# A change to a kernel

A Trainium2 kernel in Tile. Each change is traced through the code before it is run; then its result is given, and at the end why.

## The inputs

The reference program's inputs, by name, type and shape:

~~~text
L0_attn_a_x: float32 [8, 512, 256]
L0_attn_a_Win: float32 [256, 512]
L0_attn_a_bin_: float32 [512]
L0_attn_a_Bp: float32 [512, 16]
L0_attn_a_Cp: float32 [16, 512]
L0_attn_a_Dp: float32 [512]
L0_attn_a_Wout: float32 [512, 256]
L0_attn_a_bout: float32 [256]
L0_attn_b_Wqkv: float32 [768, 256]
L0_attn_b_Wout: float32 [256, 256]
L0_ffn_router_w: float32 [16, 256]
L0_ffn_bias: float32 [16]
L0_ffn_gate_w: float32 [16, 256, 256]
L0_ffn_up_w: float32 [16, 256, 256]
L0_ffn_down_w: float32 [16, 256, 256]
L0_ffn_sh_gate_w: float32 [256, 512]
L0_ffn_sh_up_w: float32 [256, 512]
L0_ffn_sh_down_w: float32 [512, 256]
~~~

## The kernel

This version passes the check below. Parts that the changes do not touch are left out, as marked.

~~~python
from contextlib import ExitStack, nullcontext
import numpy as np
import concourse.bass as bass
import concourse.tile as tile
from concourse import mybir
from concourse.masks import make_identity
from concourse._compat import with_exitstack
FP = mybir.dt.float32
AF = mybir.ActivationFunctionType
ALU = mybir.AluOpType
AX = mybir.AxisListType
P = 128
SQ = 32
QUAD = P // SQ
B, T, D = 8, 512, 256
NT = T // P
KD = D // P
# ... lines 18 to 20 left out
H, DK = 16, 16
HG = 4
NO = H * DK // P
VC = DK + 1
E, F = 16, 256
NSH = 2
KF = F // P
EG, TKG, TK = 4, 2, 4
EPG = E // EG
ROUTE_SCALE = 2.5
NTOK = B * T
BLK = P
NBLK = (TK * NTOK - E) // BLK + E
REG = NTOK + BLK
LIKELY = TK * NTOK // BLK + E // 2
NROW = E * REG + BLK
SAME = 4
# ... lines 38 to 44 stand in the diff
U32 = mybir.dt.uint32
EPS = 1e-5
CLIP = 10.0
KB, COLS = 9, 6
HALVED = 1597463007.0
PACE = 2
SENT = 4
# ... lines 52 to 58 stand in the diff
TOP, LOW = float(np.exp(CLIP)), float(np.exp(-CLIP))
BANKS = [((0,), 4 * P), ((3, 1), 4 * P), ((2,), 2 * P)]
@with_exitstack
def tile_hybrid_block(
    ctx: ExitStack,
    tc: tile.TileContext,
    x_in: bass.AP,
    w_in: bass.AP,
    b_in: bass.AP,
    b_proj: bass.AP,
    c_proj_t: bass.AP,
# ... lines 70 to 83 left out
):
    nc = tc.nc
    const = ctx.enter_context(tc.tile_pool(name="const", bufs=1))
    xpool = ctx.enter_context(tc.tile_pool(name="xpool", bufs=3))
    work = ctx.enter_context(tc.tile_pool(name="work", bufs=2))
    small = ctx.enter_context(tc.tile_pool(name="small", bufs=2))
    stage, instead = {}, {}
    def bank(shape, name: str, kind: str = "one"):
        kind = instead.get(kind, kind)
        return stage[kind].tile(shape, FP, tag=kind, name=name)
    def banks_of(**many):
        pools = ExitStack()
        for kind, bufs in many.items():
            stage[kind] = pools.enter_context(
                tc.tile_pool(name=f"ps_{kind}", bufs=bufs, space=bass.MemoryType.PSUM)
            )
        return pools
    dram = ctx.enter_context(tc.tile_pool(name="dram", bufs=1, space=bass.MemoryType.DRAM))
    xg = [dram.tile([NROW, ROW], FP, name=f"xg_{i}") for i in range(2)]
    parts = [[dram.tile([NTOK + BLK, D], FP, name=f"part_{i}_{j}") for j in range(2)] for i in range(2)]
    x_tiles = {}
    def values(name: str):
        return work.tile([P, NT * (H * VC + 32 - VC)], FP, tag="v", name=name)
    def load_x(b: int):
        x_sb = xpool.tile([P, NT, D], FP, tag="x", name=f"x_{b}")
# ... lines 109 to 117 left out
    def load_sum(i: int, b: int, more, queue=nc.sync):
        x_sb = xpool.tile([P, NT, D], FP, tag="x", name=f"x{i}_{b}")
        queue.dma_start(out=more, in_=rows_of(parts[i][1], b))
        queue.dma_start(out=x_sb, in_=rows_of(parts[i][0], b))
        x_tiles[b] = x_sb
        def added():
            for t in range(0, NT, 2):
                rows = x_sb[:, t : t + 2, :]
                tc.keep_in_program_order(nc.vector.tensor_add(rows, rows, more[:, t : t + 2, :]))
                yield
        return added()
# ... lines 129 to 138 left out
    bc_parts = work.tile([P, 3, NI, DS], FP, tag="col", name="bc_parts", bufs=COLS)
# ... lines 140 to 153 left out
    def by_vector(op, *args):
        pending.append(lambda: tc.keep_in_program_order(op(*args)))
# ... lines 156 to 167 left out
    def load_expert(e: int):
        at = e * WEXP
        gu = w_all[:, at : at + 2 * KD * F].rearrange("p (s k f) -> p s k f", k=KD, s=2)
        nc.sync.dma_start(out=gu[:, 0], in_=gate_w[e].rearrange("(p k) f -> p k f", p=P))
        nc.sync.dma_start(out=gu[:, 1], in_=up_w[e].rearrange("(p k) f -> p k f", p=P))
        nc.sync.dma_start(
            out=w_all[:, at + 2 * KD * F : at + WEXP].rearrange("p (k d) -> p k d", k=KF),
            in_=down_w[e].rearrange("(k p) d -> p k d", p=P),
        )
    before = const.tile([P, EG, EG], FP, name="before")
    nc.gpsimd.memset(before, 1.0)
    nc.gpsimd.affine_select(
        out=before,
        in_=before,
        compare_op=ALU.is_gt,
        fill=0.0,
        base=0,
# ... lines 185 to 221 left out
    region = const.tile([P, E], FP, name="region")
    for e in range(E):
        nc.gpsimd.memset(region[:, e : e + 1], float(e * REG))
    steps = const.tile([P, NJ], FP, name="steps")
    nc.gpsimd.iota(steps, [[BLK, NJ]], base=0, channel_multiplier=0, allow_small_or_imprecise_dtypes=True)
    number = const.tile([P, NBLK], FP, name="number")
    nc.gpsimd.iota(number, [[1, NBLK]], base=0, channel_multiplier=0, allow_small_or_imprecise_dtypes=True)
    mine = const.tile([P, E], FP, name="mine")
# ... lines 230 to 236 left out
    cand_j = const.tile([P, CAND], FP, name="cand_j")
# ... lines 238 to 241 left out
    below = const.tile([P, E], FP, name="below")
# ... lines 243 to 261 left out
    class Piece:
        def __init__(self, columns: int, steps):
            self.columns, self.steps = columns, steps
    def behind(*pieces):
        def steps():
            for piece in pieces:
                yield from piece.steps
        return Piece(sum(piece.columns for piece in pieces), steps())
    def beside(*pieces):
        def steps():
            done = dict.fromkeys(range(len(pieces)), 0)
            while done:
                k = min(done, key=lambda k: done[k] / pieces[k].columns)
                step = next(pieces[k].steps, None)
# ... lines 276 to 280 left out
        return Piece(sum(piece.columns for piece in pieces), steps())
# ... lines 282 to 293 left out
    def some(steps, many: int):
        for _ in range(many):
            yield next(steps)
    def issue(piece):
        for _ in piece.steps:
            pass
# ... lines 300 to 303 left out
            dst = work.tile([P, KD, T], FP, tag="kb4", name=f"xT_{tag}", bufs=KB)
# ... lines 305 to 317 left out
    def normed(b: int, tag: str, place, by_vector: bool = False, pinned: bool = False, past=lambda: None):
        keep = tc.keep_in_program_order if pinned else lambda made: made
        x_sb = x_tiles[b]
        stats = small.tile([P, NT, 6], FP, tag="stats", name=f"stats_{tag}")
        mv = small.tile([P, NT, 2], FP, tag="mv", name=f"mv_{tag}")
# ... lines 323 to 326 left out
        rstd = small.tile([P, NT], FP, tag="rstd", name=f"rstd_{tag}")
        if by_vector:
            var = small.tile([P, NT], FP, tag="var", name=f"var_{tag}", bufs=1)
            keep(nc.vector.tensor_scalar(var, mv[:, :, 1], EPS, None, ALU.add))
            bits = small.tile([P, NT], I32, tag="bits", name=f"bits_{tag}", bufs=1)
            keep(nc.vector.tensor_scalar(bits, var.bitcast(I32), 1, None, ALU.logical_shift_right))
            keep(nc.vector.tensor_scalar(rstd.bitcast(I32), bits, -1.0, HALVED, ALU.mult, ALU.add))
            off = small.tile([P, NT], FP, tag="off", name=f"off_{tag}", bufs=1)
            for _ in range(3):
                keep(nc.vector.tensor_mul(off, rstd, rstd))
                keep(nc.vector.scalar_tensor_tensor(off, off, -0.5, var, ALU.mult, ALU.mult))
                keep(nc.vector.scalar_tensor_tensor(rstd, off, 1.5, rstd, ALU.add, ALU.mult))
            yield
        else:
            nc.vector.tensor_scalar(rstd, mv[:, :, 1], EPS, None, ALU.add)
            nc.gpsimd.tensor_tensor(rstd, rstd, neg_half, ALU.pow)
        xn = place()
        for t in range(NT):
            with tc.issue_after(past().ins) if past() is not None else nullcontext():
                keep(
                    nc.vector.tensor_scalar(
                        xn[:, t, :], x_sb[:, t, :], mv[:, t, 0:1], rstd[:, t : t + 1], ALU.subtract, ALU.mult
# ... lines 349 to 351 left out
    def kb4(name: str):
        return work.tile([P, NT, D], FP, tag="kb4", name=name, bufs=KB)
# ... lines 354 to 370 left out
    class Scan:
        mixture, ahead, copies = 0, 1, by_scalar
        early = 0
        norms, scores, choose = (0.08, 0.2, 0.32, 0.4), (0.48, 0.52, 0.61, 0.66), (0.71, 0.97)
        last_rows, last_scores = (0.26, 0.33), (0.43, 0.46)
        def load(self, b: int):
            if b + 1 < B and b > 0:
# ... lines 378 to 380 left out
        def end(self):
            pass
        def project(self, b: int, xnT):
            def steps():
# ... lines 385 to 388 left out
            return xnT, Piece(NT, steps())
        def main(self, b: int, xnT):
            tag = f"s{b}"
            def steps():
                y_sb = []
                for c in range(NI):
# ... lines 395 to 404 left out
                    xi = work.tile([P, T], FP, tag="col", name=f"xi_{tag}_{c}", bufs=COLS)
                    nc.scalar.activation(xi, pz, AF.Sigmoid, bias=bias)
                    nc.vector.scalar_tensor_tensor(xi, pz, bias, xi, ALU.add, ALU.mult)
                    state = work.tile([P, T], FP, tag="col", name=f"state_{tag}_{c}", bufs=COLS)
                    nc.vector.tensor_tensor_scan(state, decay.to_broadcast([P, T]), xi, 0.0, ALU.mult, ALU.add)
                    nc.scalar.mul(xi, xi, d_sb[:, c : c + 1])
                    if c % 2 == 0:
                        y_sb.append(work.tile([P, 2, T], FP, tag="kb4", name=f"y_{tag}_{c}", bufs=KB))
                    nc.vector.scalar_tensor_tensor(
                        y_sb[-1][:, c % 2, :], state, bc_sb[:, c : c + 1], xi, ALU.mult, ALU.add
# ... lines 415 to 417 left out
                yield from add_projection(b, lambda c: y_sb[c // 2][:, c % 2, :], w_out_sb, NI, tag)
            return Piece((KD + 1) * NI * T + NT * NI * D, steps())
    def kept(values, rows: int, n: int, most: int, tag: str):
        sel = small.tile([P, rows, n], FP, tag=f"sel{n}", name=f"sel_{tag}")
        step = min(rows, T // (n * n))
        for r in range(0, rows, step):
            shape = [P, step, n, n]
            v = values[:, r : r + step, :]
            other = v.unsqueeze(2).to_broadcast(shape)
            own = v.unsqueeze(3).to_broadcast(shape)
            gt = work.tile([P, step, n, n], FP, tag="col", name=f"gt_{tag}_{r}", bufs=COLS)
            eq = work.tile([P, step, n, n], FP, tag="col", name=f"eq_{tag}_{r}", bufs=COLS)
            nc.vector.tensor_tensor(gt, other, own, ALU.is_gt)
            nc.vector.tensor_tensor(eq, other, own, ALU.is_equal)
            nc.vector.tensor_mul(eq, eq, before[:, 0:n, 0:n].unsqueeze(1).to_broadcast(shape))
            nc.vector.tensor_add(gt, gt, eq)
            nc.vector.tensor_reduce(sel[:, r : r + step, :], gt, AX.X, ALU.add)
        nc.vector.tensor_scalar(sel, sel, float(most), None, ALU.is_lt)
# ... lines 436 to 442 stand in the diff
            self.held = {}
            self.rest = choices(i, b, self.tag, self.held, b < B - 1)
        def place(self):
            rows = work.tile([P, NT, ROW], FP, tag="rows", name=f"sorted_{self.tag}")
            tc.keep_in_program_order(
                nc.gpsimd.iota(
                    rows[:, :, D + 2 * TK :].bitcast(I32), [[P, NT], [0, SAME]], base=self.b * T, channel_multiplier=1
                )
            )
            self.held["rows"] = rows
            return rows[:, :, 0:D]
        def norm(self, by_vector: bool = False):
            past = (lambda: gained.get(self.b - 1)) if self.i == 0 else lambda: None
            return normed(self.b, self.tag, self.place, by_vector, past=past)
        def scores(self):
            yield from turned(
                lambda: self.held["rows"][:, :, 0:D],
                self.tag,
                lambda xnT: self.held.update(xnT=xnT),
                self.copies,
                past=wide if self.i == 0 and self.b == B - 2 else None,
            )
            yield from logits(self.i, self.b, self.tag, self.held)
    def logits(i: int, b: int, tag: str, held):
# ... lines 467 to 478 left out
        for _ in range(NT):
            yield
        turned_pl = work.tile([P, NT, SQ], FP, tag="col", name=f"logit_{tag}", bufs=COLS)
        nc.vector.transpose(turned_pl, pl)
        pl = turned_pl[:, :, 0:E]
        score = small.tile([P, NT, E], FP, tag="score", name=f"score_{tag}")
        if i == 0:
            nc.scalar.activation(score, pl, AF.Sigmoid)
        else:
            nc.scalar.activation(score, pl, AF.Exp, scale=-1.0)
            nc.vector.tensor_scalar(score, score, 3.0e38, 1.0, ALU.min, ALU.add)
            nc.vector.reciprocal(score, score)
        held["score"] = score
    def choices(i: int, b: int, tag: str, held, paced: bool):
        rows, score = held["rows"], held["score"]
        s = small.tile([P, NT, E], FP, tag="s", name=f"s_{tag}")
        nc.vector.tensor_add(s, score, rb_sb.unsqueeze(1).to_broadcast([P, NT, E]))
        s4 = s.rearrange("p t (g i) -> p (t g) i", i=EPG)
        hi = small.tile([P, NT * EG, 2], FP, tag="hi", name=f"hi_{tag}")
        lo = small.tile([P, NT * EG, 2], FP, tag="lo", name=f"lo_{tag}")
        nc.vector.tensor_tensor(hi, s4[:, :, 0:2], s4[:, :, 2:4], ALU.max)
        nc.vector.tensor_tensor(lo, s4[:, :, 0:2], s4[:, :, 2:4], ALU.min)
        top = small.tile([P, NT * EG, 3], FP, tag="top", name=f"top_{tag}")
# ... lines 502 to 505 left out
        group = small.tile([P, NT, EG], FP, tag="group", name=f"group_{tag}")
# ... lines 507 to 509 left out
        m = gsel.rearrange("p t g -> p (t g)").unsqueeze(2).to_broadcast([P, NT * EG, EPG])
        nc.vector.tensor_mul(s4, s4, m)
        nc.vector.scalar_tensor_tensor(s4, m, -1.0, s4, ALU.add, ALU.add)
        yield
        best = small.tile([P, NT, 8], FP, tag="best", name=f"best_{tag}")
        which = small.tile([P, NT, 8], U32, tag="which", name=f"which_{tag}")
# ... lines 516 to 520 left out
        chosen = rows[:, :, D + TK : D + 2 * TK]
        nc.vector.tensor_copy(chosen, which[:, :, 0:TK])
        shape = [P, NT, TK, E]
        pick = work.tile(shape, FP, tag="col", name=f"pick_{tag}", bufs=COLS)
        nc.vector.tensor_tensor(
            pick,
            chosen.unsqueeze(3).to_broadcast(shape),
            numbers.unsqueeze(1).unsqueeze(1).to_broadcast(shape),
            ALU.is_equal,
        )
        by_expert = pick.rearrange("p t k e -> p t e k")
        sel = small.tile([P, NT, E], FP, tag="sel", name=f"sel_{tag}")
        nc.vector.tensor_reduce(sel, by_expert, AX.X, ALU.add)
        yield
        pr = bank([P, 2, NT, E], f"pr_{tag}")
        flat = sel.rearrange("p t e -> p (t e)")
        with tc.issue_after(wide[-1].ins) if b == B - 2 else nullcontext():
            nc.tensor.matmul(pr[:, 0].rearrange("p t e -> p (t e)"), lhsT=tri, rhs=flat, start=True, stop=True)
            nc.tensor.matmul(pr[:, 1].rearrange("p t e -> p (t e)"), lhsT=ones, rhs=flat, start=True, stop=True)
        row = small.tile([P, NT + 1, E], FP, tag="row", name=f"row_{tag}", bufs=3)
        nc.vector.tensor_copy(row[:, 0, :], counts[i])
# ... lines 542 to 550 stand in the diff
        def of_choices(values, tag: str):
            found = work.tile(shape, FP, tag="col", name=f"found_{tag}", bufs=COLS)
            nc.vector.tensor_mul(
                found,
                pick,
                values.unsqueeze(2).to_broadcast(shape),
            )
            got = small.tile([P, NT, TK], FP, tag="choices", name=f"choices_{tag}")
            nc.vector.tensor_reduce(got, found, AX.X, ALU.add)
            return got
        slots = small.tile([P, NT * TK], U32, tag="slots", name=f"slots_{tag}")
        places = of_choices(where, f"w{tag}").rearrange("p t k -> p (t k)")
        if not paced:
            nc.vector.tensor_copy(slots, places)
        yield
        gain = of_choices(score, f"s{tag}")
        den = small.tile([P, NT], FP, tag="den", name=f"den_{tag}")
        nc.vector.tensor_reduce(den, gain, AX.X, ALU.add)
        nc.vector.tensor_scalar(den, den, 1e-20, None, ALU.add)
        nc.vector.reciprocal(den, den)
        gained[b] = nc.vector.scalar_tensor_tensor(
            rows[:, :, D : D + TK], gain, ROUTE_SCALE, den.unsqueeze(2).to_broadcast([P, NT, TK]), ALU.mult, ALU.mult
        )
        yield
# ... lines 575 to 580 stand in the diff
                free(
                    f"xg{i}",
                    nc.gpsimd.indirect_dma_start(
                        out=xg[i],
                        out_offset=bass.IndirectOffsetOnAxis(ap=slots[:, at : at + 1], axis=0),
                        in_=rows[:, t, :],
                        in_offset=None,
                    ),
                )
                yield
# ... lines 591 to 596 stand in the diff
        nc.vector.tensor_copy(ends, counts[i][0:1, :])
        _, at = nc.values_load_multi_w_load_instructions(
            ends,
            engines=[mybir.EngineType.SP],
            min_val=0,
            max_val=E * REG - BLK,
            skip_runtime_bounds_check_because="a region's start and at most NTOK rows",
        )
# ... lines 605 to 647 stand in the diff
        pe = bank([P, NBLK], f"pe_{tag}")
        for c in range(CAND):
            nc.tensor.matmul(
                pe, lhsT=cand_e.to_broadcast([P, P]), rhs=chosen[:, c, :], start=(c == 0), stop=(c == CAND - 1)
            )
        expert = small.tile([P, NBLK], FP, tag="expert", name=f"expert_{tag}", bufs=1)
        nc.scalar.copy(expert, pe)
        lines = work.tile([1, 2, NBLK], I32, tag="col", name=f"lines_{tag}", bufs=COLS)
        for which in range(2):
            pl = bank([1, NBLK], f"pl_{tag}_{which}")
            for c in range(CAND):
                nc.tensor.matmul(
                    pl, lhsT=cand_at[:, which, c : c + 1], rhs=chosen[:, c, :], start=(c == 0), stop=(c == CAND - 1)
                )
            if which == 0:
                nc.vector.tensor_copy(lines[:, 0, :], pl)
            else:
                behind_all = small.tile([1, NBLK], FP, tag="spare", name=f"spare_{tag}", bufs=1)
                nc.vector.tensor_scalar(
# ... lines 667 to 676 stand in the diff
        def values(n: int):
            many = min(4, (LIKELY if n < LIKELY else NBLK) - n)
            _, w = nc.values_load_multi_w_load_instructions(
                weight_at[:, n : n + many],
                engines=[PE, ACT, DVE],
                min_val=0,
                max_val=(E - 1) * WEXP,
                skip_runtime_bounds_check_because="a count of at most E - 1 experts, times WEXP",
            )
            for j in range(many):
                held[n + j].insert(0, w[j])
                known.add(n + j)
        def places(n: int):
            many = min(8, (LIKELY if n < LIKELY else NBLK) - n)
            _, r = nc.values_load_multi_w_load_instructions(
                row_at[:, n : n + many],
                engines=[SP],
                min_val=0,
                max_val=NROW - BLK,
                skip_runtime_bounds_check_because="the blocks table stays within the sorted rows",
            )
            for j in range(many):
                held[n + j] = [r[j]]
        def load(n: int):
            if n not in held:
                places(n)
            if n < 2:
                rows = work.tile([P, NT, ROW], FP, tag="rows", name=f"rows_{i}_{n}")
                rows = rows.rearrange("p t c -> p (t c)")[:, 0:HALF]
            else:
                if n % 2 == 0:
                    pairs[:] = [work.tile([P, 2, HALF], FP, tag="kb4", name=f"rows_{i}_{n}", bufs=KB)]
                rows = pairs[0][:, n % 2, :]
            block = bass.ds(held[n][-1], BLK)
# ... lines 711 to 719 left out
            held[n].append(rows)
        def fetch(n: int):
            if n == 0:
                both = xpool.tile([P, NT, D], FP, tag="x", name=f"both_{i}").rearrange("p t d -> p (t d)")
            for half, (copy, name) in enumerate(((nc.scalar.copy, "gate"), (nc.vector.tensor_copy, "up"))):
                if n == 0:
                    here = both[:, half * KD * F : (half + 1) * KD * F]
                    copy = nc.vector.tensor_copy
                else:
                    here = work.tile([P, KD * F], FP, tag="col", name=f"{name}_{i}_{n}", bufs=COLS)
                copy(here, w_all[:, bass.ds(held[n][0] + half * KD * F, KD * F)])
                held[n].append(here)
        def turn(n: int):
            rows = held[n][2]
            xT = rows[:, ROW : ROW + D]
            if n in heads:
                pt = bank([P, KD, P], f"pt_{i}_{n}", "misc")
                for k in range(KD):
                    nc.tensor.transpose(pt[:, k, :], rows[:, 0:D].rearrange("p (q k) -> p k q", k=KD)[:, k], ident)
                nc.scalar.copy(xT, pt.rearrange("p k q -> p (k q)"))
            else:
                with tc.issue_after(acts[-1].ins) if acts else nullcontext():
                    turns[n] = nc.vector.transpose(
                        xT.rearrange("p (k b s) -> p k b s", k=KD, b=QUAD),
                        rows[:, 0:D].rearrange("p (b i k) -> p k b i", b=QUAD, k=KD),
                    )
        def up(n: int):
            _, _, rows, *both = held[n]
            ph = [bank([P, KF * P], f"ph_{i}_{n}_{s}", f"big{s}") for s in range(2)]
            for s in range(2):
                for f in range(KF):
                    for k in range(KD):
                        nc.tensor.matmul(
                            ph[s][:, f * P : (f + 1) * P],
                            lhsT=both[s][:, k * F + f * P : k * F + (f + 1) * P],
# ... lines 755 to 760 left out
            with tc.issue_after(turns.pop(n + 1).ins) if n + 1 in turns else nullcontext():
                nc.vector.tensor_mul(act, ph[0], act)
            made = nc.vector.tensor_mul(act, ph[1], act)
            acts.append(made)
            gain = small.tile([P, TK + 1], FP, tag="gain", name=f"gain_{i}_{n}", bufs=4)
            with tc.issue_after(made.ins):
                nc.vector.scalar_tensor_tensor(
                    gain[:, 0:TK],
                    rows[:, D + TK : D + 2 * TK],
                    expert[:, n : n + 1],
                    rows[:, D : D + TK],
                    ALU.is_equal,
                    ALU.mult,
                )
            nc.vector.tensor_reduce(gain[:, TK : TK + 1], gain[:, 0:TK], AX.X, ALU.add)
            held[n][3:] = [act, gain]
        def down(n: int):
            w, _, rows, act, gain = held.pop(n)
# ... lines 779 to 788 left out
            nc.scalar.mul(y, py, gain[:, TK : TK + 1])
            nc.gpsimd.indirect_dma_start(
                out=parts[i][n % 2],
                out_offset=bass.IndirectOffsetOnAxis(
                    ap=rows[:, D + 2 * TK : D + 2 * TK + 1].bitcast(U32), axis=0
# ... lines 794 to 796 left out
                compute_op=ALU.add,
            )
        def run(first: int, last: int):
            acts.clear()
            turns.clear()
            heads.update((first, first + 1, *range(first, last, BY_PE)))
            coming = iter(range(first, last))
# ... lines 804 to 828 left out
        _, (needed,) = nc.values_load_multi_w_load_instructions(
            many, min_val=0, max_val=NBLK, skip_runtime_bounds_check_because="a count of blocks"
# ... lines 831 to 834 left out
    def shared_experts(i: int, b: int, xnT_of, tanh: bool):
        tag = f"m{i}_{b}"
        def steps():
# ... lines 838 to 841 left out
                act = work.tile([P, KF, T], FP, tag="kb4", name=f"act_{tag}_{n}", bufs=KB)
# ... lines 843 to 858 left out
                    sig = work.tile([P, T], FP, tag="col", name=f"sig_{tag}_{n}_{f}", bufs=COLS)
# ... lines 860 to 888 left out
    def spot(kind: str, rows: int):
        first, many, n = spots[kind]
        spots[kind][2] = (n + 1) % many
        at = first_expert * WEXP + (first + n) * NT * D
        return w_all[:, at : at + NT * D].rearrange("p (a b) -> p a b", a=rows)
    class Attention:
        mixture, ahead, copies = 1, 2, by_both
        early = 2
# ... lines 897 to 903 left out
        def project(self, b: int, xnT):
# ... lines 905 to 908 left out
            def steps():
                nc.gpsimd.memset(v_sb, 1.0)
                for o in range(NO):
                    for which in range(2):
# ... lines 913 to 923 left out
                        else:
                            nc.scalar.mul(k_sb[0][:, o, :], pq, parity[:, 0:1])
                            nc.vector.tensor_scalar(k_sb[1][:, o, :], pq, parity[:, 1:2], None, ALU.mult)
# ... lines 927 to 944 left out
            return (q_sb, k_sb, v_sb), Piece(2 * NO * KD * T + NT * KD * D, steps())
        def main(self, b: int, made):
# ... lines 947 to 949 left out
            def weights(o: int, w: int, i: int, at):
                tiles, cols = BANKS[i]
                ps, es = [], []
                for two in range(2):
                    name = f"{tag}_{o}_{w}_{i}_{two}"
                    ps.append(bank([P, 2, T], f"ps_{name}", "pair"))
                    if cols == T:
                        es.append(spot("es", 2))
                    else:
                        es.append(work.tile([P, 2, cols], FP, tag="col", name=f"es_{name}", bufs=COLS))
                col = 0
                for c in tiles:
                    n = T - c * P
                    for j in range(HG):
                        r = slice(32 * j, 32 * j + 32)
                        nc.tensor.matmul(
                            ps[j // 2][:, j % 2, col : col + n],
# ... lines 967 to 971 left out
                        at[c, j] = es[j // 2][:, j % 2, col : col + n]
                    col += n
                mixed = len(tiles) * P
                for two in range(2):
# ... lines 976 to 978 left out
                    nc.vector.scalar_tensor_tensor(
# ... lines 980 to 982 left out
                        limit.unsqueeze(1).to_broadcast([P, 2, mixed]),
# ... lines 984 to 989 left out
            def mix(o: int, w: int, i: int, at):
                if i == 0:
                    at["po"] = bank([P, T], f"po_{tag}_{o}_{w}")
                for c in BANKS[i][0]:
                    for j in range(HG):
                        h = 8 * o + 2 * j + w
                        nc.tensor.matmul(
                            at["po"][32 * j : 32 * j + 32, c * P : T],
                            lhsT=v_sb[:, c, h * VC : h * VC + 32],
                            rhs=at[c, j],
# ... lines 1000 to 1004 left out
            def share(o: int, w: int, at):
                tr = work.tile([P, T // SQ, SQ], FP, tag="col", name=f"tr_{tag}_{o}_{w}", bufs=COLS)
                nc.vector.transpose(tr.rearrange("p q c -> p (q c)"), at["po"])
                rec = small.tile([P, T // SQ], FP, tag="rec", name=f"rec_{tag}_{o}_{w}")
                nc.vector.reciprocal(rec, tr[:, :, DK])
                both = held.setdefault(o, tr)
                nc.vector.tensor_mul(
                    both[:, :, w * DK : (w + 1) * DK],
                    tr[:, :, 0:DK],
                    rec.unsqueeze(2).to_broadcast([P, T // SQ, DK]),
                )
                if w == 1:
                    nc.vector.transpose(held["oT"][:, o, :], both.rearrange("p q c -> p (q c)"))
            def steps():
                held["oT"] = work.tile([P, NO, T], FP, tag="kb4", name=f"oT_{tag}", bufs=KB)
                groups = [(o, w, {}) for o in range(NO) for w in range(2)]
                close = 1 < b < B - 1
                last = None
                for o, w, at in groups:
                    for i in range(len(BANKS)):
                        columns = weights(o, w, i, at)
                        if last is not None and not close:
                            yield columns
                            columns = 0
                        if last is not None:
                            columns += mix(*last[0:2], i, last[2])
                        yield columns
                    if last is not None:
                        share(*last)
                        yield 0
                    last = o, w, at
                for i in range(len(BANKS)):
                    yield mix(*last[0:2], i, last[2])
                share(*last)
# ... lines 1039 to 1045 stand in the diff
            if kind == "v":
                return values(name)[:, 0 : NT * D].rearrange("p (t d) -> p t d", t=NT)
            return work.tile([P, NT, ROW], FP, tag="rows", name=name)
        held = {}
        def place():
            held["xn"] = free_home("v", f"early_{b}")
            return held["xn"]
        steps = []
        def begin():
            held["added"] = load_sum(0, b, free_home("v", f"more_{b}"))
        def add():
            for _ in held["added"]:
                pass
            steps.append(normed(b, f"l1_{b}", place, by_vector=True))
        def step(many: int):
            for _ in range(many):
                next(steps[-1], None)
        def turn():
            def home(name: str):
                tile = free_home("rows", name)
                return tile.rearrange("p t c -> p (t c)")[:, 0 : KD * T].rearrange("p (k q) -> p k q", k=KD)
            steps.append(turned(lambda: held["xn"], f"l1_{b}", lambda xnT: ready.update({b: xnT}), by_both, home))
# ... lines 1068 to 1082 stand in the diff
        xT, xn, made, routes, sends = {}, {}, {}, {}, []
        def norm(b: int, first: bool = False):
            def place():
                xn[b] = kb4(f"xn_{i}_{b}")
                return xn[b]
            return normed(b, f"l{i}_{b}", place, first, first)
        def turn(b: int, copies=layer.copies):
            return turned(lambda: xn.pop(b), f"l{i}_{b}", lambda xnT: xT.update({b: xnT}), copies)
        def project(b: int):
            made[b], piece = layer.project(b, xT.pop(b))
            return piece
        def store(b: int):
            nc.sync.dma_start(out=rows_of(parts[i][0], b), in_=x_tiles[b])
        def experts(b: int):
# ... lines 1097 to 1104 stand in the diff
                first = i == 0 and b == 0
                issue(Piece(0, norm(b, first)))
                issue(Piece(0, turn(b, by_both if first else layer.copies)))
                if first:
                    load_shared()
            if b == 0:
                issue(project(b))
        def first_two():
            layer.load(1)
            issue(Piece(0, norm(1, True)))
            for _ in range(2):
                pending.pop(0)()
            main = layer.main(0, made.pop(0))
            issue(Piece(0, some(main.steps, NI)))
            issue(Piece(0, turn(1)))
            issue(project(1))
            second = layer.main(1, made.pop(1))
            issue(Piece(0, some(second.steps, NI)))
            issue(main)
            return Piece(second.columns - NI * KD * T, second.steps)
# ... lines 1125 to 1131 left out
        for b in range(1 if begun else 0, B):
            pieces = [begun or layer.main(b, made.pop(b))]
            begun = None
            nxt, last = b + layer.ahead, b == B - 1
            fill = []
            if layer.ahead > 1 and not last:
                fill.append(project(b + 1))
            if b > 1:
                shared_sum = experts(b - 2)
                if last:
                    each = shared_sum.columns // 12
                    rest = Piece((12 - HELD) * each, shared_sum.steps)
                    many = HELD * each if layer.mixture else HELD * each * 3 // 2
                    shared_sum = Piece(many, some(shared_sum.steps, HELD))
                fill.append(shared_sum)
                pieces.append(timed(sends.pop(), 0.1, 0.14, 0.18, *spread(0.22, 0.66 if last else 0.86, NT * TK)))
            if fill:
                pieces.append(behind(*fill))
            if b > 0:
                r = start_route(b - 1)
                if last:
                    pieces.append(timed(r.norm(), *spread(0.0, 0.12, NT), *spread(*layer.last_rows, NT)))
                else:
                    first, then, rows, full = layer.norms
                    pieces.append(timed(r.norm(), *spread(first, then, NT), *spread(rows, full, NT)))
                sends.append(r.rest)
                if last:
                    pieces += [
                        timed(r.scores(), *layer.last_scores, *spread(0.5, 0.56, NT)),
                        timed(some(r.rest, PICKS), *spread(0.57, 0.67, PICKS - 1), 0.76),
                        timed(some(r.rest, 3 + SENT), 0.79, 0.81, 0.83, *spread(0.85, 1.0, SENT)),
                    ]
                else:
                    pieces += [
                        timed(r.scores(), *layer.scores[:2], *spread(*layer.scores[2:], NT)),
                        timed(some(r.rest, PICKS), *spread(*layer.choose, PICKS)),
                    ]
            if nxt < B:
                added = layer.load(nxt)
                if added is not None:
                    pieces.append(timed(added, 0.24, 0.28))
                pieces += [
                    timed(norm(nxt), *spread(0.32, 0.44, NT), *spread(0.56, 0.64, NT)),
                    timed(turn(nxt), 0.75, 0.79),
                ]
            issue(beside(*pieces))
            if layer.ahead == 1 and nxt < B:
                issue(project(nxt))
            if i == 0 and b == 2:
                for make in pending:
                    make()
        layer.end()
        r = start_route(B - 1)
        chain = 3 + PICKS
        issue(
            beside(
                behind(rest, experts(B - 2)),
                timed(r.norm(by_vector=True), *spread(0.0, 0.05, 2 * NT)),
                timed(sends.pop(), *spread(0.0, 0.5, NT * TK - SENT)),
                timed(r.scores(), 0.2, 0.22, *spread(0.28, 0.33, NT)),
                timed(some(r.rest, chain + 8), *spread(0.36, 0.68, chain), *spread(0.7, 1.0, 8)),
            )
        )
        table = []
        issue(
            beside(
                experts(B - 1),
                timed(r.rest, *spread(0.0, 0.5, NT * TK - 8)),
                timed(blocks(i, table), 0.03, 0.14, 0.26, 0.38),
            )
        )
        return table
    with banks_of(one=8):
        table = stretch(Scan())
        wqkv_sb, wo_sb = load_attention_weights()
    with banks_of(big0=2, big1=2, misc=2, y=2):
        instead["one"] = "misc"
        routed(0, table, {**prepared(0), **prepared(1)})
        del instead["one"]
# ... lines 1211 to 1285 stand in the diff
    ("L0_attn_a_bin_", False),
    ("L0_attn_a_Bp", False),
    ("L0_attn_a_Cp", True),
    ("L0_attn_a_Dp", False),
    ("L0_attn_a_Wout", False),
    ("L0_attn_a_bout", False),
    ("L0_attn_b_Wqkv", True),
    ("L0_attn_b_Wout", True),
    ("L0_ffn_router_w", True),
    ("L0_ffn_bias", False),
    ("L0_ffn_gate_w", False),
# ... lines 1297 to 1302 left out
def kernel(**inputs):
    import numpy as np
    import concourse.bacc as bacc
    from concourse.bass_utils import run_bass_kernel_spmd
    nc = bacc.Bacc("TRN2", target_bir_lowering=False, num_devices=1)
    arrays, args = {}, []
    for name, turned in _INS:
# ... lines 1310 to 1312 left out
        args.append(nc.dram_tensor(f"in_{name}_dram", a.shape, mybir.dt.from_np(a.dtype), kind="ExternalInput").ap())
    args.append(nc.dram_tensor("out_0_dram", (B, T, D), FP, kind="ExternalOutput").ap())
# ... lines 1315 to 1318 left out
~~~

## The check

Each version is built for the chip and then run in the instruction-level simulator with its race detector on. The run must end, and the outputs must be finite and agree with the reference within bounds. A version can fail by a data race, a semaphore race, a deadlock, NaN or inf, wrong values, a read of memory that it has not written, or a refusal by the build. The simulator fills memory that was never written with NaN and refuses most reads of bytes that still belong to an earlier tile. Tile gives a tile its slot at its first write; tiles of one tag take their slots in the order in which the code first writes them, while other ready work may be reordered; a deadlock over slots is found when the kernel is built. The race detector takes semaphore waits and drains, with what follows from them, as order. Queue order serves between TensorE's matmuls and transposes, except in the row-tile case below; on another engine it does not order a compute instruction's write after an earlier compute instruction's read, whatever the distance. It also counts as data races, when nothing orders them, two engines on one PSUM bank and 32-partition quadrant, reads included; two matmuls from different row tiles of one tiling mode into one bank and quadrant; and two Pool instructions in which different Q7 cores both read or both write the same 16 partitions, the cores being counted from each operand's start partition. A wait on an engine's compute instruction covers its earlier compute instructions. Most reads of SBUF or PSUM bytes last written under another tensor's name are refused, padding included.

## Change 1, to the kernel above

~~~diff
--- before.py
+++ after.py
@@ -38,7 +38,7 @@
 ROW = D + 2 * TK + SAME
 HALF = ROW + D
 NJ = NTOK // BLK
-DONE = [min(E * (b + 1) * NT, NBLK) for b in range(B)]
+DONE = [min((b + 1) * TK * T // BLK + E - 1, NBLK) for b in range(B)]
 CAND = NJ * E // P
 WEXP = 2 * KD * F + KF * D
 I32 = mybir.dt.int32
@@ -52,7 +52,6 @@
 HELD = 6
 AHEAD = 6
 BY_PE = 3
-SUMMED = {0: DONE[0], 1: 76, 2: 88, 3: 110, 4: 127}
 PICKS = 5
 ES, QK = 6, 6
 ATT_SCALE = 0.25
@@ -436,7 +435,7 @@
         return sel
     counts = [region, region]
     gained = {}
-    upto = {}
+    ranks = [{}, {}]
     class Route:
         def __init__(self, i: int, b: int, copies):
             self.i, self.b, self.tag, self.copies = i, b, f"m{i}_{b}", copies
@@ -542,9 +541,6 @@
         for t in range(NT):
             nc.vector.tensor_add(row[:, t + 1, :], pr[:, 1, t, :], row[:, t, :])
         counts[i] = row[:, NT, :]
-        if i == 1 and b in SUMMED:
-            upto[b] = small.tile([1, E], FP, tag=f"upto_{b}", name=f"upto_{b}", bufs=1)
-            nc.vector.tensor_copy(upto[b], row[0:1, NT, :])
         where = small.tile([P, NT, E], FP, tag="where", name=f"where_{tag}", bufs=1)
         nc.vector.tensor_add(where, pr[:, 0], row[:, 0:NT, :])
         yield
@@ -575,6 +571,9 @@
         for t in range(NT):
             for k in range(TK):
                 at = t * TK + k
+                if b < B - 1 and at == PACE:
+                    for _ in ranked(i, b):
+                        pass
                 if paced and at % PACE == 0:
                     pair = slice(at, at + PACE)
                     tc.keep_in_program_order(nc.scalar.copy(slots[:, pair], places[:, pair]))
@@ -591,6 +590,38 @@
     def free(group: str, made):
         tc.declare_no_dep(made.ins, group=group, reason="rows of their own")
         tc.add_to_no_dep_group(group, made.ins)
+    def ranked(i: int, b: int):
+        was, tag = ranks[i], f"{i}_{b}"
+        whole = small.tile([P, E], I32, tag="whole", name=f"whole_{tag}", bufs=1)
+        nc.vector.scalar_tensor_tensor(whole, counts[i], float(BLK - 1), region, ALU.add, ALU.subtract)
+        nc.vector.tensor_scalar(whole, whole, BLK.bit_length() - 1, None, ALU.logical_shift_right)
+        nb = small.tile([P, E], FP, tag="nb", name=f"nb_{tag}")
+        nc.vector.tensor_copy(nb, whole)
+        ends = small.tile([P, 3], FP, tag="ends_of", name=f"ends_{tag}")
+        total, own, base = (ends[:, n : n + 1] for n in range(3))
+        nc.vector.tensor_reduce(total, nb, AX.X, ALU.add)
+        each = small.tile([P, 2, E], FP, tag="each", name=f"each_{tag}", bufs=1)
+        nc.vector.tensor_mul(each[:, 0, :], nb, mine)
+        new = nb
+        if was:
+            new = each[:, 1, :]
+            nc.vector.tensor_sub(new, nb, was["nb"])
+        nc.vector.tensor_mul(each[:, 1, :], new, below)
+        nc.vector.tensor_reduce(ends[:, 1:3], each, AX.X, ALU.add)
+        yield
+        if was:
+            nc.vector.tensor_sub(base, base, was["own"])
+            nc.vector.tensor_add(base, base, was["total"])
+        at = small.tile([P, 2, CAND], FP, tag="at", name=f"at_{tag}")
+        here, among = at[:, 0, :], at[:, 1, :]
+        nc.vector.tensor_scalar(among, cand_j, own, None, ALU.is_lt)
+        if was:
+            nc.vector.scalar_tensor_tensor(among, cand_j, was["own"], among, ALU.is_ge, ALU.mult)
+        nc.vector.tensor_scalar(here, cand_j, base, 1.0, ALU.add, ALU.add)
+        nc.vector.tensor_mul(here, here, among)
+        if was:
+            nc.vector.tensor_add(here, here, was["at"])
+        was.update(nb=nb, own=own, total=total, at=here)
     def blocks(i: int, table):
         tag = f"b{i}"
         ends = small.tile([1, E], I32, tag="ends", name=f"ends_{tag}", bufs=1)
@@ -605,43 +636,22 @@
         for e in range(E):
             free(f"xg{i}", nc.sync.dma_start(out=xg[i][bass.ds(at[e], BLK), :], in_=zeros))
         yield
-        n = small.tile([P, E], FP, tag="n", name=f"n_{tag}", bufs=1)
-        nc.vector.tensor_sub(n, counts[i], region)
-        shape = [P, E, NTOK // BLK]
-        more = work.tile(shape, FP, tag="col", name=f"more_{tag}", bufs=COLS)
-        nc.vector.tensor_tensor(
-            more, n.unsqueeze(2).to_broadcast(shape), steps.unsqueeze(1).to_broadcast(shape), ALU.is_gt
-        )
-        nb = small.tile([P, E], FP, tag="nb", name=f"nb_{tag}", bufs=1)
-        nc.vector.tensor_reduce(nb, more, AX.X, ALU.add)
-        total = small.tile([P, 1], FP, tag="total", name=f"total_{tag}", bufs=1)
-        nc.vector.tensor_reduce(total, nb, AX.X, ALU.add)
+        rank = ranked(i, B - 1)
+        next(rank)
+        yield
+        for _ in rank:
+            pass
+        total, at = ranks[i]["total"], ranks[i]["at"]
+        nc.vector.tensor_scalar(at, at, -1.0, None, ALU.add)
         many = small.tile([1, 1], I32, tag="many", name=f"many_{tag}", bufs=1)
         nc.vector.tensor_copy(many, total[0:1, :])
-        yield
-        shape = [P, CAND, E]
-        place = cand_j.unsqueeze(2).to_broadcast(shape)
-        each = nb.unsqueeze(1).to_broadcast(shape)
-        has = work.tile(shape, FP, tag="col", name=f"has_{tag}", bufs=COLS)
-        nc.vector.tensor_tensor(has, each, place, ALU.is_gt)
-        ahead = work.tile(shape, FP, tag="col", name=f"ahead_{tag}", bufs=COLS)
-        nc.vector.tensor_tensor(ahead, each, place, ALU.min)
-        also = work.tile(shape, FP, tag="col", name=f"also_{tag}", bufs=COLS)
-        nc.vector.tensor_mul(also, has, below.unsqueeze(1).to_broadcast(shape))
-        nc.vector.tensor_add(ahead, ahead, also)
-        nc.vector.tensor_mul(has, has, mine.unsqueeze(1).to_broadcast(shape))
-        at = small.tile([P, 2, CAND], FP, tag="at", name=f"at_{tag}", bufs=1)
-        nc.vector.tensor_reduce(at[:, 0, :], ahead, AX.X, ALU.add)
-        nc.vector.tensor_reduce(at[:, 1, :], has, AX.X, ALU.add)
-        nc.vector.scalar_tensor_tensor(at[:, 0, :], at[:, 0, :], 1.0, at[:, 1, :], ALU.add, ALU.mult)
-        nc.vector.tensor_scalar(at[:, 0, :], at[:, 0, :], -1.0, None, ALU.add)
         shape = [P, CAND, NBLK]
         yield
         chosen = work.tile(shape, FP, tag="kb4", name=f"chosen_{tag}", bufs=KB)
         nc.vector.tensor_tensor(
             chosen,
             number.unsqueeze(1).to_broadcast(shape),
-            at[:, 0, :].unsqueeze(2).to_broadcast(shape),
+            at.unsqueeze(2).to_broadcast(shape),
             ALU.is_equal,
         )
         yield
@@ -667,10 +677,10 @@
                     behind_all, number[0:1, :], total[0:1, :], float(E * REG), ALU.is_ge, ALU.mult
                 )
                 nc.vector.tensor_add(lines[:, 1, :], pl, behind_all)
-        table += [lines[:, 0, :], lines[:, 1, :], expert, many, nb]
+        table += [lines[:, 0, :], lines[:, 1, :], expert, many]
         yield
     def routed(i: int, table, beside):
-        weight_at, row_at, expert, many, _ = table
+        weight_at, row_at, expert, many = table
         ACT, DVE = mybir.EngineType.Activation, mybir.EngineType.DVE
         PE, SP = mybir.EngineType.PE, mybir.EngineType.SP
         held, heads, known, turns, pairs, acts = {}, set(), set(), {}, [], []
@@ -1039,7 +1049,7 @@
                 yield 0
                 yield from add_projection(b, lambda c: held["oT"][:, c, :], wo_sb, KD, tag)
             return Piece(2 * NO * 2 * NT * T + NT * KD * D, steps())
-    ready, unturned = {}, {}
+    ready = {}
     def prepared(b: int):
         first = DONE[b]
         def free_home(kind: str, name: str):
@@ -1068,15 +1078,9 @@
         plan = [begin, add, lambda: step(NT), lambda: step(1), lambda: step(NT + 1)]
         after = {}
         for at, do in zip((0, 8, 9, 10, 11), plan):
-            after.setdefault(min(first + at, LIKELY), []).append(do)
-        if first + 14 < LIKELY:
-            for at, do in zip((12, 12, 13), (turn, lambda: step(1), lambda: step(2))):
-                after.setdefault(first + at, []).append(do)
-        else:
-            def turn_later():
-                turn()
-                yield from steps[-1]
-            unturned[b] = turn_later()
+            after.setdefault(first + at, []).append(do)
+        for at, do in zip((12, 12, 13), (turn, lambda: step(1), lambda: step(2))):
+            after.setdefault(first + at, []).append(do)
         return after
     def stretch(layer):
         i = layer.mixture
@@ -1097,8 +1101,6 @@
             return shared_experts(i, b, lambda: routes.pop(b).held["xnT"], i == 1)
         for b in range(layer.ahead):
             if b < layer.early:
-                if b in unturned:
-                    issue(Piece(0, unturned.pop(b)))
                 xT[b] = ready.pop(b)
             else:
                 layer.load(b)
@@ -1211,75 +1213,31 @@
     with banks_of(one=4, pair=2):
         table = stretch(Attention())
     with banks_of(big0=2, big1=2, misc=2, y=2):
-        beside = (nc.sync, nc.sync)
-        def sum_of(b: int, homes, queues=(nc.sync, nc.scalar)):
-            both = []
+        def rows_at(of, b: int, some):
+            return of[b * T : (b + 1) * T, :].rearrange("(p t) d -> p t d", p=P)[:, some, :]
+        def add_up(b: int, both, some, queue):
+            first, second = (tile[:, some, :] for tile in both)
+            tc.keep_in_program_order(nc.vector.tensor_add(first, first, second))
+            queue.dma_start(out=out[b].rearrange("(p t) d -> p t d", p=P)[:, some, :], in_=first)
+        sums, whole = {}, slice(0, NT)
+        def load_both(b: int):
+            other = values(f"sum_{b}_1")[:, 0 : NT * D].rearrange("p (t d) -> p t d", t=NT)
+            sums[b] = [xpool.tile([P, NT, D], FP, tag="x", name=f"sum_{b}_0"), other]
+            for j in range(2):
+                nc.sync.dma_start(out=sums[b][j], in_=rows_at(parts[1][j], b, whole))
+        plan = {}
+        for b in range(B - 1):
+            plan.setdefault(DONE[b], []).append(lambda b=b: load_both(b))
+            plan.setdefault(DONE[b] + 8, []).append(lambda b=b: add_up(b, sums.pop(b), whole, nc.sync))
+        routed(1, table, plan)
+        b, queues = B - 1, (nc.sync, nc.scalar)
+        both = [work.tile([P, NT, D], FP, tag="kb4", name=f"sum_{b}_{j}", bufs=KB) for j in range(2)]
+        halves = [slice(t, t + NT // 2) for t in range(0, NT, NT // 2)]
+        for some in halves:
             for j, queue in enumerate(queues):
-                both.append(homes(j))
-                queue.dma_start(
-                    out=both[j],
-                    in_=parts[1][j][b * T : (b + 1) * T, :].rearrange("(p t) d -> p (t d)", p=P),
-                )
-            return both
-        def add_up(b: int, both, queues=(nc.sync, nc.scalar)):
-            added = nc.vector.tensor_add(both[0], both[0], both[1])
-            if queues is beside:
-                tc.keep_in_program_order(added)
-            queues[b % 2].dma_start(out=out[b].rearrange("(p t) d -> p (t d)", p=P), in_=both[0])
-        sums = {}
-        def early(b: int):
-            def homes(j: int):
-                tile = xpool.tile([P, NT, D], FP, tag="x", name=f"sum_{b}_0") if j == 0 else values(f"sum_{b}_1")
-                return tile.rearrange("p t d -> p (t d)") if j == 0 else tile[:, 0 : NT * D]
-            return {
-                SUMMED[b]: [lambda: sums.update({b: sum_of(b, homes, beside)})],
-                SUMMED[b] + 8: [lambda: add_up(b, sums.pop(b), beside)],
-            }
-        late = small.tile([1, 1], I32, tag="late", name="late", bufs=1)
-        lates = small.tile([1, len(SUMMED)], FP, tag="lates", name="lates", bufs=1)
-        nc.gpsimd.memset(lates, 0.0)
-        def check(b: int):
-            nb = table[4]
-            one = small.tile([1, E + 2], FP, tag="one", name=f"one_{b}", bufs=1)
-            n, most, done = one[:, 0:E], one[:, E : E + 1], one[:, E + 1 : E + 2]
-            nc.vector.tensor_sub(n, upto[b], region[0:1, :])
-            shape = [1, E, NJ]
-            more = work.tile(shape, FP, tag="col", name=f"above_{b}", bufs=COLS)
-            nc.vector.tensor_tensor(
-                more, n.unsqueeze(2).to_broadcast(shape), steps[0:1, :].unsqueeze(1).to_broadcast(shape), ALU.is_gt
-            )
-            nc.vector.tensor_reduce(n, more, AX.X, ALU.add)
-            nc.vector.tensor_reduce(most, n, AX.X, ALU.max)
-            nc.vector.tensor_scalar(n, nb[0:1, :], most, None, ALU.min)
-            nc.vector.tensor_reduce(done, n, AX.X, ALU.add)
-            nc.vector.tensor_scalar(lates[:, b : b + 1], done, float(SUMMED[b]), None, ALU.is_gt)
-        def checked():
-            any_late = small.tile([1, 1], FP, tag="any_late", name="any_late", bufs=1)
-            nc.vector.tensor_reduce(any_late, lates, AX.X, ALU.add)
-            nc.vector.tensor_copy(late, any_late)
-        plan = {}
-        for b in SUMMED:
-            for at, do in early(b).items():
-                plan.setdefault(at, []).extend(do)
-            if SUMMED[b] < DONE[b]:
-                plan.setdefault(10 + 4 * b, []).append(lambda b=b: check(b))
-        plan.setdefault(40, []).append(checked)
-        routed(1, table, plan)
-        def at_the_end(b: int):
-            add_up(b, sum_of(b, lambda j: work.tile([P, NT * D], FP, tag="kb4", name=f"sum_{b}_{j}", bufs=KB)))
-        _, (again,) = nc.values_load_multi_w_load_instructions(
-            late,
-            engines=[mybir.EngineType.SP, mybir.EngineType.Activation, mybir.EngineType.DVE],
-            min_val=0,
-            max_val=len(SUMMED),
-            skip_runtime_bounds_check_because="a count of batches",
-        )
-        with tc.If(again > 0):
-            for b in SUMMED:
-                at_the_end(b)
-        for b in range(B):
-            if b not in SUMMED:
-                at_the_end(b)
+                queue.dma_start(out=both[j][:, some, :], in_=rows_at(parts[1][j], b, some))
+        for some, queue in zip(halves, queues):
+            add_up(b, both, some, queue)
 _INS = [
     ("L0_attn_a_x", False),
     ("L0_attn_a_Win", False),
~~~

### Trace

1. Hunks in order.
 - `DONE` becomes `min((b + 1) * TK * T // BLK + E - 1, NBLK)`.
 - `SUMMED` and `upto` go; `ranks = [{}, {}]` arrives.
 - `choices` calls `ranked(i, b)` at `at == PACE` for b < 7.
 - `ranked` is new: small tags `whole`, `nb`, `ends_of`, `each`, `at`.
 - `blocks` takes its numbers from `ranks[i]`, and `table` has four entries.
 - `prepared` loses the late branch and `unturned`.
 - The final sum uses `load_both` and `add_up` at DONE keys (tags x, v), and batch 7 in halves (kb4).

2. Is DONE a true bound? After batch b the experts hold 2048(b+1) choices. The sum of ceil(n_e/128) is at most 16(b+1) + 16*127/128, so 16(b+1)+15. DONE is therefore 31, 47, 63, 79, 95, 111, 127, 143. NBLK = 16368//128 + 16 = 127 + 16 = 143, so b=7 agrees. The bound needs blocks ordered by the batch that opens them, which step 3 tests.

3. `ranked`, by hand. `whole` = counts + 127 - region = n_e + 127, written as int32, at most 4223 and exact. The shift is `BLK.bit_length() - 1` = 7, giving ceil(n_e/128). Int32 in and out with an immediate is the form that `bits` has in `normed`.
 - First trip, `was` empty: total = sum nb, own = sum nb*mine, base = sum nb*below. `here` = (j + base + 1) where j < own, else 0.
 - Middle trip, say own going 2 to 4, previous total 24, new blocks below 3: base = 3 - 2 + 24 = 25. Candidate j=2 gets 28, that is place 27 plus one, and 27 = 24 + 3. `among` is j<4 and j>=2, so older candidates get 0 here and keep their place through `was["at"]`.
 - Last trip: `blocks` subtracts 1, so non-blocks hold -1 and match no `number`. The removed code gave the same encoding with `(ahead+1)*has - 1`.
 Do `mine` and `below` mean what is needed? Their fills are left out. The removed lines used `has*mine` to pick the own expert and `has*below` to count earlier experts at the same level, which is the same meaning.
 A batch's rows follow earlier rows of the expert (`counts[i] = row[:, NT, :]` feeds `row[:, 0, :]`), so they lie in blocks j < nb_e(b), all placed below total(b) <= DONE[b].

4. Does `ranked(i, b)` see the counts of b and not of b+1? Printed yields before the send loop are five; `chain = 3 + PICKS` = 8 suggests that three more are in left-out lines, and those lie before `sel`. In iteration b, `sends.pop()` carries route b-2 through 19 resumes, counts update and at == 2 included; route b-1 runs only PICKS = 5, stopping at `sel`. The next counts update comes one iteration later.
 Iteration 7: route 5 sends within 0.22 to 0.66; route 6 updates counts from 0.79 and its 3+SENT = 7 resumes cover at = 0..3, so `ranked(i, 6)` runs there. Route 7 starts after. Route 7 skips the call, and `blocks`, issued after counts are final, makes rank 7. Order 0..7 holds.

5. Slots. `nb`, `ends_of` and `at` take the default two of `small`. Trip b reads the tiles of b-1 and writes its own; those of b-2 were last read in trip b-1, earlier in code. `whole` and `each` have one slot, with all readers inside the trip. `row` has three, and its extra reader comes before the next update. No slot waits on something later in the code. The in-place `tensor_mul(each[:, 1, :], new, below)` uses exactly the same elements. For mixture 1 `ranks[1]` starts empty, so nothing stale enters.

6. Operands. `own`, `base` and `was["own"]` are [P,1] fp32 pointer scalars. An immediate 1.0 beside a pointer is allowed: the Trainium skill's Vector engine page says a scalar operand is an immediate or a [P,1] operand. All inputs start at partition 0, so the two-quadrant hang does not arise. Same-engine read after write needs a semaphore there; these are tracked Tile tiles, so the waits are generated. The reduce maps [P,2,16] to [P,2].

7. `blocks`. `at` first names registers for `at[e]`, and is rebound only after the zero DMAs. Yields stay five: zeros, `next(rank)`, rest, chosen, end. `total[0:1, :]` is partition 0 of a written column. `table` is unpacked as four names; its only fifth use, `check`, is removed. `steps` remains written and unread, harmless.

8. `prepared`. Keys for b=0: 31, 39 to 44. For b=1: 47, 55 to 60. The dict merge loses none. `more_0` is last read by the add at 39 and `early_0` by the turn at 43 to 44, so `more_1` at 47 and `early_1` around 56 get the two v slots. The turned homes take the two `rows` slots; `rows_0_0` and `rows_0_1` are done after down(1). Does b=1 reach `ready`? It now takes the same turn and 1+2 steps as b=0, whose `xT[b] = ready.pop(b)` depends on them. PSUM `misc` has two slots and is renamed by `instead`.

9. Key timing. The loop that calls the plan is left out (804 to 828). The removed check flagged `done > SUMMED[b]` only, so key K was taken to mean that blocks 0..K-1 have issued their scatters; the new keys use that same meaning. Worst case 31 also needs nearly every expert to hold one row of an extra block; a typical total is about 24, so some slack exists.

10. Final sum. Keys are 31, 39, ... 127, 135, all below LIKELY = 136, so none falls into the conditional part. One batch's load and add are finished before the next load (8 then 8 blocks), so x and v rotate. Reads of `parts[1][j]` follow tracked scatters, and later scatters wait for them. Does a pinned add close a cycle? It waits for a sync DMA that waits only for earlier work; no.
 Batch 7 comes after everything: halves t 0:2 and 2:4 are disjoint, both loaded before their add. `for some in halves` rebinds the helper `some`, but every `stretch` has been issued by then, and `rows_at` and `add_up` have their own parameter.

11. Space: roughly 350 bytes are added to `small` and about 600 removed (five `upto`, `n`, `total`, `one`, `lates`, others). No growth.

12. Weighing. No fault was followed to a failure. The riskiest access is the read of batch b in `parts` at the much earlier DONE keys, closed by `base + was["total"] - was["own"]` with the ceil bound; what remains open is the left-out plan loop. The forecast is a pass.

Verdict before the run: it passes the check (chance of passing: 83 in 100).

### Result

The version read memory that it had not written, or went out of bounds.

~~~text
RuntimeError: Attempt to read data for sbuf tensor mine_150 (id: 33) accessed memory that's uninitialized
~~~

## Trying a fix

The message names `mine`, which `ranked` reads in `nc.vector.tensor_mul(each[:, 0, :], nb, mine)`. Its fill is left out; likely it goes through `by_vector`, which only appends to `pending`. Apart from two calls popped in `first_two`, `pending` is made under `if i == 0 and b == 2:`, after `issue(beside(*pieces))` of that iteration. Route 0 enters `sends` in iteration 1 and is popped in iteration 2, so the added call `ranked(i, b)` at `at == PACE` reads `mine`, and then `below` and `cand_j`, one step ahead of their fills. Before the change `blocks` read them, at the stretch's end. The repair can make the deferred fills before iteration 2 issues its pieces. Making the whole list at the end of iteration 1 covers all three constants and keeps their order.

~~~diff
--- before.py
+++ after.py
@@ -1180,5 +1180,5 @@
             if layer.ahead == 1 and nxt < B:
                 issue(project(nxt))
-            if i == 0 and b == 2:
+            if i == 0 and b == 1:
                 for make in pending:
                     make()
~~~

The deferred fills now precede the first `ranked(0, 0)` in program order, so Tile makes its reads of `mine`, `below` and `cand_j` wait for them. No tile or slot is added, and the list is still made once. The risk is a left-out deferred operation whose input comes only in iteration 2, which is unlikely for constants. The early keys in `prepared` and the final sum have not been reached by the run, so a second fault there remains possible. Chance of passing: 77 in 100.

The patched version passed the check.

The pass confirms that making the deferred operations before iteration 2 is enough; the patched version was not run on a chip. The patch cures the fault and keeps the whole change. It gives up only the later place of those operations, behind iteration 2's pieces. That `below` and `cand_j` are filled through `pending` too is a guess at left-out lines, which the cause states as fact; the run did not test them singly. The fill of `mine` is left out as well; the pass bears out that it goes through `pending`, since only the place of that loop differs.

## Why change 1 failed

The deciding rule is the check's: no read of bytes that have not been written. Code order decides what a read finds, because `by_vector` issues nothing until its closure is called. In the passing kernel the removed readers of these constants stood in `blocks`, issued after `layer.end()`, and that place protected them.

A chip would be harmed too (not run): `own` would come from leftover SBUF bytes, and `at` carries the resulting places on to `blocks`.

The trace in hindsight. Step 3 stopped short, though what it states holds. It asked whether `mine` and `below` "mean what is needed" and closed on the removed code's use of them. That settles meaning, not time: the removed reads stood in `blocks`, after all batches.

Step 4 had the needed fact, that `sends.pop()` carries route b-2 past `at == 2`, but compared it only with `counts`. No step visited `pending`. The printed `by_vector` and `for make in pending:` show that constants may be filled late, which made any early read of one the place to suspect.

Step 12 accordingly named the wrong riskiest access. Step 11's figure for what is added is low: the new small tiles come to 408 raw bytes per partition, against 584 removed, so its conclusion of no growth stands before any padding.

To carry over. When a change moves the read of a constant earlier, find where its fill is issued, deferred closures such as `pending` included, and compare that loop trip with the first new read.
